# A change to a kernel

A Trainium2 kernel in raw Bass. Each change is traced through the code before it is run; then its result is given, and at the end why.

## The inputs

From the reference program:

~~~python
kernel_name = 'mk_flamingo_gated_d2_seqx_r8_8b016d'
~~~

The reference program's inputs, by name, type and shape:

~~~text
x: float32 [32, 128, 128]
ctx_1024: float32 [32, 77, 128]
g_xattn: float32 [2]
g_ffn: float32 [2]
L0_xattn_Wq: float32 [128, 512]
L0_xattn_Wk: float32 [128, 512]
L0_xattn_Wv: float32 [128, 512]
L0_xattn_Wo: float32 [512, 128]
L0_xattn_bo: float32 [128]
L0_ffn_Wr: float32 [8, 128]
L0_ffn_br: float32 [8]
L0_ffn_Wl1: float32 [8, 128, 512]
L0_ffn_bl1: float32 [8, 512]
L0_ffn_Wl2: float32 [8, 256, 128]
L0_ffn_bl2: float32 [8, 128]
L0_ffn_biases_N: float32 [8]
L1_xattn_Wq: float32 [128, 128]
L1_xattn_bq: float32 [128]
L1_xattn_Wk: float32 [128, 128]
L1_xattn_bk: float32 [128]
L1_xattn_Wv: float32 [128, 128]
L1_xattn_bv: float32 [128]
L1_xattn_Wo: float32 [128, 128]
L1_xattn_bo: float32 [128]
L1_ffn_router_w: float32 [8, 128]
L1_ffn_w1: float32 [8, 128, 256]
L1_ffn_w2: float32 [8, 256, 128]
~~~

## The kernel

This version passes the check below. Parts that the changes do not touch are left out, as marked.

~~~python
from contextlib import ExitStack
import concourse.bass as bass
from concourse import mybir
ALU = mybir.AluOpType
ACT = mybir.ActivationFunctionType
AX = mybir.AxisListType
F32 = mybir.dt.float32
F32R = mybir.dt.float32r
U32 = mybir.dt.uint32
I32 = mybir.dt.int32
P = 128
EPS = 1e-5
PSUM_BANK = 512
PSUM_BANKS = 8
NSEQ, SEQ, D, NKEY = 32, 128, 128, 77
INNER0, NEXP, TWOH0, HID1 = 512, 8, 512, 256
DK0, DK1, NH0, NH1 = 64, 8, 8, 16
UH = 8
DV1 = DK1 + 1
GS = 4
NG = NSEQ // GS
GT = GS * SEQ
GK = GS * NKEY
CTX_ROWS = NSEQ * NKEY
CTX_BLOCKS = (CTX_ROWS + P - 1) // P
FULL_BLOCKS = CTX_ROWS // P
CTX_TAIL = CTX_ROWS - FULL_BLOCKS * P
CTX_SETS = CTX_BLOCKS // GS
ROW1 = 4 * DK1
UNIT_ROWS = UH * NKEY
CHUNKS = (UNIT_ROWS + P - 1) // P
chunk_rows = [min(P, UNIT_ROWS - c * P) for c in range(CHUNKS)]
chunk_key = [c * P % NKEY for c in range(CHUNKS)]
CHUNK_SETS = (range(0, 4), range(4, CHUNKS))
V1_WINDOW = 108
REP = max(k + n for k, n in zip(chunk_key, chunk_rows))
REP_COPIES = (REP + NKEY - 1) // NKEY
U1 = 2 * NSEQ
S_BANK = (0, 1)
PT_BANK = (2, 3)
O_BANK = 4
V_BANK = 6
OY_BANK = 7
MOE_BANK = 7
UP_BANK = (0, 1)
HT_BANK = 2
X_BANK = 3
Y_BANK = (4, 6)
HALVES = 2
HG = NG // HALVES
HT = NSEQ // HALVES
BLOCKS = (2 * HT * P + NEXP * (P - 1)) // P
SPARE = BLOCKS - 2 * HT
REGION = HT * P + P
SLOTS = NEXP * REGION + SPARE * P
LAYER_BLOCKS = HALVES * BLOCKS
XR, YR, GR = 4, 4, 3
AHEAD = 3
N_CONSTANTS = 23
def route_tasks(layer, spacing, lag, steps):
    at = {}
    for g in range(NG):
        u = spacing * g + lag
        chain = [(kind, layer, g) for kind in ("mnorm", "mnormalize", "mturn", "route", "rank", "lead")]
        if g % HG == HG - 1:
            chain += [(kind, layer, g // HG) for kind in ("totals", "blocks", "tails")]
        for t, step in zip(chain, steps[0]):
            at.setdefault(u + step, []).append(t)
        for j, step in enumerate(steps[1]):
            at.setdefault(u + step, []).append(("scatter", layer, g, j))
    return at
def attention0_steps(tasks):
    background = [("ctx", i) for i in range(2, CTX_SETS)] + [("weights1",), ("tables", 0), ("bias_rows",)]
    background += [("expert", 0, e) for e in range(NEXP)] + [("tables", 1)]
    for u in range(NSEQ + 4):
        step = []
        if u < NSEQ:
            ahead = u if u == 0 else u + 1
            if u == 0 or ahead % GS == 0:
                g = ahead // GS + 1
                pending = prepare_attention0(g) if g < NG else []
            left = GS - 1 if u == 0 else GS - ahead % GS
            step.append(("score0", u))
        if 0 <= u - 2 < NSEQ:
            step.append(("weigh0", u - 2))
        if u < NSEQ:
            step.append(("v0", u, 0))
        if 0 <= u - 1 < NSEQ:
            step.append(("turn0", u - 1))
        if u < NSEQ:
            step.append(("v0", u, 1))
            step.append(("divide0", u))
            n = -(-len(pending) // left)
            step += pending[:n]
            pending = pending[n:]
            step.append(("bias0", u))
        step += tasks.get(u, [])
        if background:
            step.append(background.pop(0))
        if u == NSEQ - 1:
            step += [("fetch", i) for i in range(AHEAD)]
        yield step
def attention1_steps(tasks):
    per = 2 * GS
    for u in range(U1 + 5):
        step = []
        if u < U1:
            ahead = u if u == 0 else u + 1
            if u == 0 or ahead % per == 0:
                g = ahead // per + 1
                pending = prepare_attention1(g) if g < NG else []
            left = per - 1 if u == 0 else per - ahead % per
            step.append(("score1", u))
        if 0 <= u - 3 < U1:
            step.append(("weigh1", u - 3))
        if u < U1 and u % per == 0:
            step.append(("v1", u // per))
        if u < U1 and u % 2:
            step.append(("rows1", u // 2, 0))
        if 0 <= u - 2 < U1:
            step.append(("turn1", u - 2))
        if u < U1:
            n = -(-len(pending) // left)
            step += pending[:n]
            pending = pending[n:]
            step.append(("rows1", u // 2, 1) if u % 2 else ("bias1", u // 2))
        if 0 <= u - 4 < U1 and u % 2:
            step.append(("o_turn", (u - 4) // 2))
        if 0 <= u - 5 < U1 and u % 2 == 0:
            step.append(("project", (u - 5) // 2))
        if u < U1:
            step.append(("exp1", u))
        if u % 2 and u // 2 < HT:
            step.append(("gather", 0, HT + u // 2))
        if u % 2 == 0 and 0 <= u // 2 - 2 < HT:
            step.append(("combine", 0, HT + u // 2 - 2))
        step += tasks.get(u, [])
        if u == U1 - 1:
            step += [("fetch", LAYER_BLOCKS + i) for i in range(AHEAD)]
        yield step
def prepare_attention0(g):
    out = [("norm", g)]
    for head in range(NH0):
        out.append(("k0", g, head))
        if head == 2:
            out.append(("normalize", g))
        if head == 5:
            out.append(("xt", g))
    return out
def prepare_attention1(g):
    n = NG + g
    out = [("v1_ones",)] if g == 0 else []
    out += [("norm", n), ("k1", g), ("normalize", n)]
    for j in range(GS):
        out.append(("diag1", g, j))
        if j == 0:
            out.append(("xt", n))
        if j == 1:
            out.append(("q1", g))
    return out
def expert_steps(layer, tasks, begun, after):
    first = layer * LAYER_BLOCKS
    late = [t for u in sorted(tasks) if u >= begun for t in tasks[u]]
    rest = False
    for s in range(LAYER_BLOCKS + 4):
        step = []
        if 0 <= s - 2 < LAYER_BLOCKS:
            step.append(("up", first + s - 2))
        if 0 <= s - 3 < LAYER_BLOCKS:
            step.append(("hturn", first + s - 3))
        if AHEAD <= s + AHEAD < LAYER_BLOCKS:
            step.append(("fetch", first + s + AHEAD))
        if s < LAYER_BLOCKS:
            step.append(("turn", first + s))
        if 0 <= s - 4 < LAYER_BLOCKS:
            step += [("down", first + s - 4), ("store", first + s - 4)]
        if rest:
            rest = False
        elif s >= 5 and late:
            step.append(late.pop(0))
            rest = step[-1][0] != "scatter"
        b = (s - BLOCKS - 6) // 2
        if s % 2 and 0 <= b < HT:
            step.append(("gather", layer, b))
        if s % 2 == 0 and 0 <= b - 2 < HT:
            step.append(("combine", layer, b - 2))
        if s >= BLOCKS - 12 and after:
            step += after.pop(0)
        yield step
def order():
    first = prepare_attention0(0)
    out = [first[0], ("turn_weight", 0), ("turn_weight", 1), ("ctx", 0), ("wqk", 0), ("wqk", 1), ("turn_weight", 2)]
    out += first[1:] + [("wvo", 0), ("wvo", 1), ("ctx", 1), ("gates",)]
    tasks = [route_tasks(0, GS, 6, (range(9), (5, 6, 7, 8))), route_tasks(1, 2 * GS, 13, ((0, 2, 3, 4, 6, 7, 8, 9, 10), (7, 9, 11, 13)))]
    after0 = [[("expert", 1, e)] for e in range(NEXP)] + [[]] * 24 + [[t] for t in prepare_attention1(0)]
    phases = [(attention0_steps(tasks[0]), NSEQ), (expert_steps(0, tasks[0], NSEQ + 4, after0), LAYER_BLOCKS + 2),
              (attention1_steps(tasks[1]), U1 + 1), (expert_steps(1, tasks[1], U1 + 5, []), LAYER_BLOCKS)]
    begun = 0
    for i, (phase, alone) in enumerate(phases):
        after = phases[i + 1][0] if i + 1 < len(phases) else iter(())
        for _ in range(alone - begun):
            out += next(phase)
        begun = 0
        for step in phase:
            out += step
            out += next(after, [])
            begun += 1
        if i + 1 < len(phases):
            out += next(after)
            begun += 1
    last = [(kind, 1, b) for b in range(HT, NSEQ) for kind in ("gather", "combine")]
    return out + last
def flamingo_two_layers(nc, a, out):
    plan = order()
    splits = [t for t in plan if t[0] in ("ctx", "wqk", "wvo", "k0", "xt", "q1", "k1")]
    place = {t: k for k, t in enumerate(splits)}
    split_bank, split_free = [], []
    for k, t in enumerate(splits):
        early = t[0] in ("ctx", "wqk", "wvo", "k0") or (t[0] == "xt" and t[1] < NG)
        split_bank.append((5, 7)[k % 2] if early else 5)
        split_free.append(max((j + 1 for j in range(k) if split_bank[j] == split_bank[k]), default=0))
    def xt_count(n):
        return place["xt", n] + 1
    def bank_read(t):
        if t in place:
            return "split_lo", place[t] + 1
        if t[0] in ("mturn", "route", "rank"):
            return {"mturn": "xm_t", "route": "logits_read", "rank": "rank_read"}[t[0]], t[1] * NG + t[2] + 1
        if t[0] == "totals":
            return "totals_read", t[1] * HALVES + t[2] + 1
        return ("o_t", t[1] + 1) if t[0] == "o_turn" else ("x_attn", NSEQ + t[1] + 1)
    moe_bank_free, last = {}, None
    for t in plan:
        if t[0] in ("mturn", "route", "rank", "totals", "o_turn", "project") or (t in place and split_bank[place[t]] == MOE_BANK):
            moe_bank_free[t] = bank_read(last) if last else ("split_lo", 0)
            last = t
    x_rows = [nc.dram_tensor(f"x_rows{k}", [SLOTS, D], F32, kind="Internal").ap() for k in range(2 * HALVES)]
    y_rows = [nc.dram_tensor(f"y_rows{k}", [BLOCKS * P, D], F32, kind="Internal").ap() for k in range(2 * HALVES)]
    with ExitStack() as stack:
        def sbuf(name, shape, dt=F32):
            return stack.enter_context(nc.sbuf_tensor(name, shape, dt))
        named = {}
        def sem(name):
            if name not in named:
                named[name] = stack.enter_context(nc.semaphore(name))
            return named[name]
        class Waits:
            def __init__(self, eng):
                self.eng, self.passed = eng, {}
            def wait_ge(self, name, n):
                if n > self.passed.get(name, 0):
                    self.passed[name] = n
                    self.eng.wait_ge(sem(name), n)
# ... lines 254 to 263 left out
        wqk_h, wqk_l, wvo_h, wvo_l = (products.enter_context(nc.sbuf_tensor(n, [P, NH0, D], F32R))
# ... lines 265 to 273 left out
        with nc.sbuf_tensor("attention_raw", [P, NEXP, TWOH0], F32) as attention_raw:
            raw = [attention_raw[:, i, :] for i in range(NEXP)]
        with nc.sbuf_tensor("o_both", [P, 2, 2, D], F32) as o_both:
            o_sb, o_t = o_both[:, 0, :, :], o_both[:, 1, :, :]
        up_l = sbuf("up_l", [P, NEXP, TWOH0], F32R)
        with nc.sbuf_tensor("ctx_raw", [P, CTX_BLOCKS, D], F32) as ctx_raw:
            ctx_stage = ctx_raw[:, :, :]
        down = sbuf("down", [P, NEXP, 2, 2, D])
        bias_rows = sbuf("bias_rows", [16, TWOH0], F32R)
        down_bias = sbuf("down_bias", [P, NEXP, D])
        router = [sbuf(f"router{l}", [P, NEXP]) for l in (0, 1)]
# ... lines 285 to 344 left out
        row_of = sbuf("row_of", [P, 2 * HALVES, BLOCKS], I32)
        bias_pick = sbuf("bias_pick", [16, 2 * HALVES, BLOCKS], F32R)
        gathered = sbuf("gathered", [P, GR, 2, D])
        up_raw = sbuf("up_raw", [P, 2, TWOH0])
        experts_only = ExitStack()
        xb_h, xb_l = (experts_only.enter_context(nc.sbuf_tensor(n, [P, 2, P], F32R)) for n in ("xb_h", "xb_l"))
        gate = experts_only.enter_context(nc.sbuf_tensor("gate", [P, 2, HID1], F32))
        hidden = experts_only.enter_context(nc.sbuf_tensor("hidden", [P, 2, HID1], F32))
        hidden_t = experts_only.enter_context(nc.sbuf_tensor("hidden_t", [P, 2, 2, P], F32))
        y_sb = experts_only.enter_context(nc.sbuf_tensor("y_sb", [P, YR, D], F32))
        experts_only.close()
        layer0_only = ExitStack()
        k0_t = layer0_only.enter_context(nc.sbuf_tensor("k0_t", [P, 2, 2, GS, NH0, NKEY], F32R))
        vo0 = layer0_only.enter_context(nc.sbuf_tensor("vo0", [NKEY, 2, NH0, D], F32))
# ... lines 359 to 369 left out
        banks = stack.enter_context(nc.psum_tensor("banks", [P, PSUM_BANKS, PSUM_BANK], F32))
        x_in = x_norm[:, :, :]
        def normal_rows(n):
            return xm[:, 0, :, :] if n == NG else x_norm[:, :, :]
# ... lines 374 to 381 left out
        def seqs(g):
            return range(g * GS, (g + 1) * GS)
        def up_stage(layer, e):
            return up_raw[:, e % 2, 0:TWOH0 if layer == 0 else HID1]
        def prob1_of(u):
            return prob_extra[:, :, :] if u % 3 == 2 else prob[:, u % 3, :, :]
# ... lines 388 to 405 left out
        for t in plan:
            n_v1 += t[0] == "v1"
            v1_before[t] = n_v1
        def of_block(i):
            return i // LAYER_BLOCKS, i // BLOCKS, i % BLOCKS
        def landed(slot, n, ring):
            return 16 * len(range(slot, n, ring))
        block = stack.enter_context(nc.Block())
        @block.sync
        def _(sync):
            w = Waits(sync)
            def load(dst, src, name, scattered=False):
                sync.dma_start(dst, src, allow_slow_non_contiguous=scattered).then_inc(sem("in_" + name), 16)
            load(x_res[:, 0:GS, :], xg[:, 0:GS, :], "x0")
# ... lines 420 to 430 left out
            for i, name in enumerate(("bq", "bk", "bv")):
                load(bqkv1[:, i:i + 1], a[f"L1_xattn_{name}"].rearrange("(p o) -> p o", o=1), "bqkv1", scattered=True)
            w.wait_ge("constants", N_CONSTANTS)
            for k in range(2 * HALVES):
                sync.dma_start(x_rows[k][NEXP * REGION:, :].rearrange("(n p) d -> p n d", p=P),
                               zero[:, :].unsqueeze(1).to_broadcast([P, SPARE, D])).then_inc(sem("spare"), 16)
            def row_register(entry, most):
                return nc.s_assert_within(sync.value_load(entry), 0, most, skip_runtime_bounds_check_because="the table is made of these")
            staged = 0
            def stage(layer, e):
                nonlocal staged
                w.wait_ge("up_split", staged - 1)
                src = (a["L0_ffn_Wl1"] if layer == 0 else a["L1_ffn_w1"])[e]
                sync.dma_start(up_stage(layer, e), src).then_inc(sem(f"in_up_slot{e % 2}"), 16)
                staged += 1
            for t in plan:
                if t[0] == "tables":
# ... lines 448 to 451 left out
                    for half in (0, 1):
                        load(down[:, :, layer, half, :], src[:, half * P:(half + 1) * P, :].rearrange("e p d -> p e d"), f"down{layer}")
                    src = a["L0_ffn_Wr"] if layer == 0 else a["L1_ffn_router_w"]
                    load(router[layer][:, :], src.rearrange("n d -> d n"), f"router{layer}", scattered=True)
                    if layer == 0:
                        for i in (0, 1):
# ... lines 458 to 462 left out
                    stage(layer, 0)
                elif t[0] == "expert" and t[2] + 1 < NEXP:
                    stage(t[1], t[2] + 1)
                elif t[0] == "tails":
# ... lines 467 to 471 left out
                elif t[0] == "fetch":
                    i = t[1]
                    layer, k, s = of_block(i)
                    w.wait_ge("row_of", k + 1)
                    w.wait_ge("spare", 16 * 2 * HALVES)
# ... lines 477 to 482 left out
                    sync.dma_start(x_in[:, i % XR, :], x_rows[k][bass.ds(r, P), :]).then_inc(sem(f"x_in{i % XR}"), 16)
                elif t[0] == "store":
                    i = t[1]
                    layer, k, s = of_block(i)
                    w.wait_ge("y_sb", i + 1)
                    sync.dma_start(y_rows[k][s * P:(s + 1) * P, :], y_sb[:, i % YR, :]).then_inc(sem(f"y_out{i % YR}"), 16)
                elif t[0] == "combine" and t[1] == 1:
                    b = t[2]
                    w.wait_ge("combined", NSEQ + b + 1)
# ... lines 492 to 494 left out
        def _(pe):
            w = Waits(pe)
            def three_pass(to, wh, wl, xh, xl):
                pe.matmul(to, wh, xh, start=True, stop=False)
                pe.matmul(to, wl, xh, start=False, stop=False)
                return pe.matmul(to, wh, xl, start=False, stop=True)
            def split_task(t):
                k = place[t]
# ... lines 503 to 505 left out
                w.wait_ge("split_lo", split_free[k])
                if bank == 5 and v1_before[t]:
                    w.wait_ge("v1_t", v1_before[t])
                if t[0] == "ctx":
# ... lines 510 to 518 left out
                elif t[0] in ("wqk", "wvo"):
# ... lines 520 to 524 left out
                    for blk in range(NH0 // 2):
# ... lines 526 to 528 left out
                        else:
                            left, right = turned_w[2][rows, cols], raw_wo0[rows, blk, :]
                        done = pe.matmul(banks[:, bank, cols], left, right, start=True, stop=True, tile_position=(rows.start, 0))
                elif t[0] == "xt":
                    n = t[1]
# ... lines 534 to 555 left out
            def score0(b):
# ... lines 557 to 559 left out
                w.wait_ge("split_lo", place["k0", g, NH0 - 1] + 1)
                w.wait_ge("shifted", b)
                if b == 0:
                    w.wait_ge("weight_turned_dve", 2)
# ... lines 564 to 568 left out
            def score1(u):
# ... lines 570 to 573 left out
                w.wait_ge("k1_diag", b + 1)
                w.wait_ge("shifted", NSEQ + u)
                w.wait_ge("hidden", LAYER_BLOCKS)
                for i, (q_part, part, k) in enumerate([(0, 0, 0), (0, 0, 1), (0, 1, 0), (0, 1, 1), (1, 0, 0), (1, 0, 1)]):
                    row = ROW1 * (2 * half + k)
# ... lines 579 to 582 left out
            def turn0(b):
                w.wait_ge("divided", b + 1)
                for k in (0, 1):
                    w.wait_ge(f"prob_t{k}", b)
                    for i in range(4):
                        done = pe.transpose(banks[0:NKEY, PT_BANK[k], i * SEQ:(i + 1) * SEQ], prob[:, b % 2, 4 * k + i, :], ident[:, :])
                    done.then_inc(sem("prob_turned"))
            def turn1(u):
                flat = prob1_of(u).rearrange("p h n -> p (h n)")
                w.wait_ge("exp", NSEQ + u + 1)
                w.wait_ge("hidden_t", LAYER_BLOCKS)
                w.wait_ge("xb_lo", LAYER_BLOCKS)
                for k, chunks in enumerate(CHUNK_SETS):
                    w.wait_ge(f"prob_t{k}", NSEQ + u)
                    for c in chunks:
                        done = pe.transpose(banks[0:chunk_rows[c], PT_BANK[k], c % 4 * SEQ:(c % 4 + 1) * SEQ],
                                            flat[:, c * P:c * P + chunk_rows[c]], ident[:, :])
                    done.then_inc(sem("prob_turned"))
            def weigh0(b):
                w.wait_ge("prob_t0", b + 1)
                w.wait_ge("prob_t1", b + 1)
                w.wait_ge("v0", 2 * b + 2)
                w.wait_ge("x_attn", b)
                for head in range(NH0):
                    done = pe.matmul(banks[:, O_BANK, 0:D], prob_t[0:NKEY, b % 2, head, :], vo0[:, b % 2, head, :],
                                     start=head == 0, stop=head == NH0 - 1)
                done.then_inc(sem("pv"))
            def weigh1(u):
# ... lines 611 to 615 left out
                w.wait_ge("o_norm", b)
                w.wait_ge("y_sb", LAYER_BLOCKS)
                for c in range(CHUNKS):
                    rows = chunk_rows[c]
                    first = ((b % 2 * 2 + half) * CHUNKS + c) * width
                    cols = width if (half, c) == (1, CHUNKS - 1) else V1_WINDOW
                    done = pe.matmul(banks[:, O_BANK, half * width:half * width + cols], prob_t[0:rows, u % 2, c, :],
                                     v1_flat[0:rows, first:first + cols], start=c == 0, stop=c == CHUNKS - 1)
                done.then_inc(sem("pv"))
            experts = {}
            def load_expert(i):
                _, k, s = of_block(i)
                w.wait_ge("expert_of", k + 1)
                experts[i] = nc.s_assert_within(pe.value_load(expert_of[0:1, k, s:s + 1]), 0, (NEXP - 1) * TWOH0,
                                                skip_runtime_bounds_check_because="the table is made of these")
            def of_expert(view, i, width):
                return view[:, bass.ds(experts[i], width)]
            for t in plan:
# ... lines 634 to 672 left out
                elif kind == "rows1":
# ... lines 674 to 676 left out
                    w.wait_ge("v1_raw", 2 * b + k)
                    w.wait_ge("y_sb", LAYER_BLOCKS)
                    for c in CHUNK_SETS[k]:
                        done = pe.transpose(banks[0:chunk_rows[c], V_BANK, c % 4 * D:(c % 4 + 1) * D],
                                            rep[:, chunk_key[c]:chunk_key[c] + chunk_rows[c]], ident[:, :])
                    done.then_inc(sem("v1_rows"))
                elif kind == "o_turn":
                    b = t[1]
                    w.wait_ge("o_norm", b + 1)
                    w.wait_ge(*moe_bank_free[t])
                    pe.transpose(banks[:, OY_BANK, 0:P], o_sb[:, b % 2, :], ident[:, :]).then_inc(sem("o_turned"))
                elif kind == "project":
                    b = t[1]
                    w.wait_ge("o_t", b + 1)
                    w.wait_ge("in_wo1", 16)
                    w.wait_ge(*moe_bank_free[t])
                    pe.matmul(banks[:, OY_BANK, 0:D], o_t[:, b % 2, :], wo1[:, :], start=True, stop=True).then_inc(sem("y"))
                elif kind == "mturn":
                    i = t[1] * NG + t[2]
                    w.wait_ge("ident", 2)
                    w.wait_ge("xm", GS * (i + 1))
                    w.wait_ge(*moe_bank_free[t])
                    for j in range(GS):
                        done = pe.transpose(banks[:, MOE_BANK, j * P:(j + 1) * P], xm[:, i % 2, j, :], ident[:, :])
                    done.then_inc(sem("xm_turned"))
                elif kind == "route":
                    layer = t[1]
                    w.wait_ge("xm_t", layer * NG + t[2] + 1)
                    w.wait_ge(f"in_router{layer}", 16)
                    w.wait_ge(*moe_bank_free[t])
                    for j in range(GS):
                        done = pe.matmul(banks[:, MOE_BANK, j * NEXP:(j + 1) * NEXP], xm_t[:, j * P:(j + 1) * P], router[layer][:, :],
                                         start=True, stop=True)
                    done.then_inc(sem("logits"))
                elif kind == "rank":
                    layer, g = t[1:]
                    i = layer * NG + g
                    first = g % HG * GS
                    ranks = banks[:, MOE_BANK, 0:GS * NEXP]
                    w.wait_ge("constants", N_CONSTANTS)
                    w.wait_ge("picked", i + 1)
                    w.wait_ge("counts", GS * (i + 1))
                    w.wait_ge(*moe_bank_free[t])
                    pe.matmul(ranks, earlier[:, :], picked[:, i % 2, :, :].rearrange("p j e -> p (j e)"), start=True, stop=False)
                    pe.matmul(ranks, ones[:, :], counts[:, i // HG % 2, first:first + GS, :].rearrange("p j e -> p (j e)"),
                              start=False, stop=True).then_inc(sem("rank_mm"))
                elif kind == "totals":
                    k = t[1] * HALVES + t[2]
                    w.wait_ge("counts", HT * (k + 1))
                    w.wait_ge(*moe_bank_free[t])
                    pe.matmul(banks[:, MOE_BANK, 0:NEXP], ones[:, :], counts[:, k % 2, HT, :], start=True, stop=True).then_inc(sem("totals_mm"))
                elif kind == "turn":
                    i = t[1]
                    layer = i // LAYER_BLOCKS
                    w.wait_ge(f"x_in{i % XR}", landed(i % XR, i + 1, XR))
                    w.wait_ge("prob_t1", NSEQ + layer * U1)
                    w.wait_ge("xb_lo", i)
                    pe.transpose(banks[:, X_BANK, 0:P], x_in[:, i % XR, :], ident[:, :]).then_inc(sem("x_turned"))
                elif kind == "up":
                    i = t[1]
                    layer, k, s = of_block(i)
                    if i not in experts:
                        load_expert(i)
                    w.wait_ge("up_split", NEXP * (layer + 1))
                    w.wait_ge("shifted", NSEQ + layer * U1)
                    w.wait_ge("hidden", i - 1)
                    w.wait_ge("xb_lo", i + 1)
                    r = i % 2
                    if layer == 0:
                        u = banks[:, UP_BANK[r], :]
                        wh, wl = (of_expert(v[:, :, :].rearrange("p e n -> p (e n)"), i, TWOH0) for v in (up_h, up_l))
                        w.wait_ge("bias_rows", 2)
                        w.wait_ge("bias_pick", k + 1)
                        pe.matmul(u, bias_pick[:, k, s:s + 1].to_broadcast([16, P]), bias_rows[:, :], start=True, stop=False)
                    else:
                        u = banks[:, UP_BANK[r], 0:HID1]
                        flat = up1[:, :, :].rearrange("p e n -> p (e n)")
                        wh, wl = (of_expert(v, i, HID1) for v in (flat, flat[:, HID1:]))
                    pe.matmul(u, xb_h[:, r, :], wh, start=layer == 1, stop=False)
                    pe.matmul(u, xb_l[:, r, :], wh, start=False, stop=False)
                    pe.matmul(u, xb_h[:, r, :], wl, start=False, stop=True).then_inc(sem("up"))
                    if (i + 1) % LAYER_BLOCKS:
                        load_expert(i + 1)
                elif kind == "hturn":
                    i = t[1]
                    w.wait_ge("hidden", i + 1)
                    w.wait_ge("hidden_t", i)
                    w.wait_ge("prob_t0", NSEQ + i // LAYER_BLOCKS * U1)
                    for half in (0, 1):
                        done = pe.transpose(banks[:, HT_BANK, half * P:(half + 1) * P], hidden[:, i % 2, half * P:(half + 1) * P], ident[:, :])
                    done.then_inc(sem("hidden_turned"))
                elif kind == "down":
                    i = t[1]
                    layer = i // LAYER_BLOCKS
                    w.wait_ge("hidden_t", i + 1)
                    w.wait_ge("y_sb", i - 1)
                    w.wait_ge(f"in_down{layer}", 32)
                    if layer == 0:
                        w.wait_ge("x_attn", NSEQ)
                        w.wait_ge("v0", 2 * NSEQ)
                    else:
                        w.wait_ge("o_norm", NSEQ)
                        w.wait_ge("v1_raw", 2 * NSEQ)
                    flat = down[:, :, :, :, :].rearrange("p e l t d -> p (e l t d)")
                    for half in (0, 1):
                        done = pe.matmul(banks[:, Y_BANK[i % 2], 0:D], hidden_t[:, i % 2, half, :],
                                         of_expert(flat[:, (2 * layer + half) * D:], i, D), start=half == 0, stop=half == 1)
                    done.then_inc(sem("y_mm"))
        @block.scalar
        def _(act):
            w = Waits(act)
            def load(dst, src, name):
                act.dma_start(dst, src).then_inc(sem("in_" + name), 16)
            for i in range(CTX_SETS):
                first, last = 4 * i, min(4 * i + 4, FULL_BLOCKS)
                load(ctx_stage[:, first:last, :], ctx_flat[first * P:last * P, :].rearrange("(n p) d -> p n d", p=P), f"ctx{i}")
            load(ctx_stage[0:CTX_TAIL, FULL_BLOCKS, :], ctx_flat[FULL_BLOCKS * P:, :], "ctx_tail")
            load(gates_raw[:, 0:2], a["g_xattn"].partition_broadcast(P), "gates")
            load(gates_raw[:, 2:4], a["g_ffn"].partition_broadcast(P), "gates")
            for t in plan:
                kind = t[0]
                if t in place:
                    src, hi, _ = split_views(t)
                    w.wait_ge("split_mm", place[t] + 1)
                    if kind == "k0" and t[1] >= 2:
                        w.wait_ge("scores", GS * (t[1] - 1))
                    if kind == "q1" and t[1] >= 2:
                        w.wait_ge("scores", NSEQ + 2 * GS * (t[1] - 1))
                    if kind == "k1" and t[1] >= 2:
                        w.wait_ge("k1_diag", GS * (t[1] - 1))
                    if kind in ("q1", "k1"):
                        w.wait_ge("pv", NSEQ)
                        w.wait_ge("in_bqkv1", 48)
                    if kind == "q1" and t[1] == 1:
                        for r in range(YR):
                            w.wait_ge(f"y_out{r}", landed(r, LAYER_BLOCKS, YR))
                    if kind == "xt":
                        n = t[1]
# ... lines 815 to 819 left out
                    if kind in ("q1", "k1"):
                        i = 0 if kind == "q1" else 1
                        done = act.activation(hi, src, ACT.Identity, bias=bqkv1[:, i:i + 1])
                    else:
                        done = act.activation(hi, src, ACT.Copy)
                    done.then_inc(sem("split_hi"))
                elif kind == "turn_weight" and t[1] == 0:
                    w.wait_ge("weight_mm", 1)
                    act.activation(turned_w[0], banks[:, weight_bank[0], :], ACT.Copy).then_inc(sem("weight_turned_act"))
# ... lines 829 to 831 left out
                elif kind == "score0":
                    b = t[1]
                    w.wait_ge("shifted", b + 1)
                    act.activation(prob[:, b % 2, :, :], prob[:, b % 2, :, :], ACT.Exp, scale=DK0 ** -0.5).then_inc(sem("exp"))
                elif kind == "v0":
# ... lines 837 to 849 left out
                elif kind == "exp1":
                    u = t[1]
                    w.wait_ge("shifted", NSEQ + u + 1)
                    act.activation(prob1_of(u), prob1_of(u), ACT.Exp, scale=DK1 ** -0.5).then_inc(sem("exp"))
                elif kind == "turn1":
# ... lines 855 to 861 left out
                elif kind == "v1":
# ... lines 863 to 867 left out
                    act.activation(v1_t[:, :, :, :], banks[:, 5, 0:GK].rearrange("p (j n) -> p j n", n=NKEY).unsqueeze(2)
                                   .to_broadcast([P, GS, REP_COPIES, NKEY]), ACT.Identity, bias=bqkv1[:, 2:3]).then_inc(sem("v1_t"))
                elif kind == "rows1":
                    b, k = t[1:]
# ... lines 872 to 882 left out
                elif kind == "mturn":
                    i = t[1] * NG + t[2]
                    w.wait_ge("xm_turned", i + 1)
                    w.wait_ge("logits", i)
                    w.wait_ge("bias_rows", 2)
                    act.activation(xm_t[:, :], banks[:, MOE_BANK, :], ACT.Copy).then_inc(sem("xm_t"))
                elif kind == "lead":
# ... lines 890 to 893 left out
                elif kind == "turn":
                    i = t[1]
                    w.wait_ge("x_turned", i + 1)
                    w.wait_ge("up", i - 1)
                    w.wait_ge("scores", NSEQ - GS if i < LAYER_BLOCKS else NSEQ + U1)
                    act.activation(xb_h[:, i % 2, :], banks[:, X_BANK, 0:P], ACT.Copy).then_inc(sem("xb_hi"))
                elif kind == "up":
                    i = t[1]
                    w.wait_ge("up", i + 1)
                    if i < LAYER_BLOCKS:
                        w.wait_ge("hidden", i - 1)
                        act.activation(gate[:, i % 2, :], banks[:, UP_BANK[i % 2], 0:HID1], ACT.Silu).then_inc(sem("gate"))
                    else:
                        w.wait_ge("hidden_turned", i - 1)
                        act.activation(hidden[:, i % 2, :], banks[:, UP_BANK[i % 2], 0:HID1], ACT.Gelu).then_inc(sem("hidden"))
                elif kind == "hturn" and t[1] < LAYER_BLOCKS:
                    i = t[1]
                    w.wait_ge("hidden_turned", i + 1)
# ... lines 912 to 914 left out
        def _(dve):
            w = Waits(dve)
            def soften(b_or_u, at, prob_view, turned):
                s_view = banks[:, S_BANK[0]:S_BANK[1] + 1, 0:4 * NKEY].rearrange("p k (s n) -> p k s n", n=NKEY)
                m_view = row_max[:, b_or_u % 2, :].rearrange("p (k s) -> p k s", k=2)
                w.wait_ge("scores", at + 1)
                dve.tensor_reduce(m_view, s_view, AX.X, ALU.max).then_inc(sem("row_max"))
                w.wait_ge("row_max", at + 1)
                w.wait_ge("prob_turned", turned)
                dve.tensor_tensor(prob_view.rearrange("p (k s) n -> p k s n", k=2), s_view,
                                  m_view.unsqueeze(3).to_broadcast([P, 2, 4, NKEY]), ALU.subtract).then_inc(sem("shifted"))
            n_mv = n_route = 0
            for t in plan:
                kind = t[0]
                if t in place:
# ... lines 930 to 936 left out
                    done.then_inc(sem("split_lo"))
                elif kind == "turn_weight" and t[1]:
                    i = t[1]
                    w.wait_ge("weight_mm", i + 1)
# ... lines 941 to 955 left out
                elif kind == "normalize":
# ... lines 957 to 962 left out
                    elif n == NG + 1:
                        w.wait_ge("x_turned", LAYER_BLOCKS)
                    elif n:
                        w.wait_ge("split_mm", xt_count(n - 1))
# ... lines 967 to 977 left out
                elif kind == "divide0":
# ... lines 979 to 983 left out
                    dve.reciprocal(inv_sum[:, b % 2, 0:UH], row_sum[:, b % 2, :]).then_inc(sem("inv_sum"))
                elif kind == "turn0" and t[1] % 4 == 0:
                    b = t[1]
                    w.wait_ge("prob_turned", 2 * b + 2)
                    w.wait_ge("pv", b - 1)
                    dve.tensor_copy(prob_t[0:NKEY, b % 2, 4:8, :].rearrange("p s n -> p (s n)"), banks[0:NKEY, PT_BANK[1], :]).then_inc(sem("prob_t1"))
                elif kind == "weigh0":
# ... lines 991 to 994 left out
                    dve.scalar_tensor_tensor(x_res[:, b, :], banks[:, O_BANK, 0:D], gates[:, 0:1], x_res[:, b, :],
                                             ALU.mult, ALU.add).then_inc(sem("x_attn"))
                elif kind == "weigh1" and t[1] % 2:
                    u = t[1]
                    b = u // 2
# ... lines 1000 to 1004 left out
                    w.wait_ge("o_turned", b - 1)
                    w.wait_ge("up", LAYER_BLOCKS)
                    dve.tensor_tensor(o_sb[:, b % 2, :].rearrange("p (h d) -> p h d", d=DK1), o_view[:, :, 0:DK1],
                                      inv.unsqueeze(2).to_broadcast([P, NH1, DK1]), ALU.mult).then_inc(sem("o_norm"))
                elif kind == "project":
                    b = t[1]
# ... lines 1011 to 1036 left out
                elif kind == "route":
# ... lines 1038 to 1045 left out
                    if layer == 0:
                        bias3 = lambda v: v[:, :].unsqueeze(1).to_broadcast([P, GS, NEXP])
                        rk = ranked[:, s, :, :]
                        w.wait_ge("in_route_bias", 32)
# ... lines 1050 to 1065 left out
                    w.wait_ge("constants", N_CONSTANTS)
                    iota3 = iota8[:, :].unsqueeze(1).to_broadcast([P, GS, NEXP])
                    for n in (0, 1):
                        dve.tensor_tensor(hot[:, i // HG % 2, n, tiles, :], iota3, top_idf[:, s, :, n:n + 1].to_broadcast([P, GS, NEXP]),
                                          ALU.is_equal).then_inc(sem("hot"))
                elif kind == "rank":
# ... lines 1072 to 1076 left out
                    dve.tensor_tensor(rank_row[:, :, :], banks[:, MOE_BANK, 0:GS * NEXP].rearrange("p (j e) -> p j e", e=NEXP),
                                      region[:, :].unsqueeze(1).to_broadcast([P, GS, NEXP]), ALU.add).then_inc(sem("rank_read"))
                    w.wait_ge("rank_read", i + 1)
                    dve.tensor_tensor(rank_hot[:, :, :, :], hot[:, i // HG % 2, :, g % HG * GS:(g % HG + 1) * GS, :], rank_row[:, :, :].unsqueeze(1).to_broadcast([P, 2, GS, NEXP]),
                                      ALU.mult).then_inc(sem("rank_hot"))
                    w.wait_ge("rank_hot", i + 1)
# ... lines 1083 to 1090 left out
                elif kind == "totals":
# ... lines 1092 to 1095 left out
                    dve.tensor_tensor(tail_row[:, k, :], total[:, :], region[:, :], ALU.add).then_inc(sem("tail_row"))
                    dve.tensor_tensor(filled[:, :, :], total[:, :].unsqueeze(2).to_broadcast([P, NEXP, HT]),
                                      block_row[:, 0:HT].unsqueeze(1).to_broadcast([P, NEXP, HT]), ALU.is_gt).then_inc(sem("filled"))
                    w.wait_ge("filled", k + 1)
                    dve.tensor_reduce(n_blocks[:, :], filled[:, :, :], AX.X, ALU.add).then_inc(sem("n_blocks"))
# ... lines 1101 to 1106 left out
                elif kind == "blocks":
                    k = t[1] * HALVES + t[2]
                    over = [P, BLOCKS, NEXP]
                    w.wait_ge("prefix", 4 * (k + 1))
                    dve.tensor_tensor(passed[:, :, :], prefix[:, 3, NEXP:].unsqueeze(1).to_broadcast(over),
                                      block_row[:, :].unsqueeze(2).to_broadcast(over), ALU.is_le).then_inc(sem("passed"))
                    w.wait_ge("passed", k + 1)
                    dve.tensor_reduce(block_e[:, :], passed[:, :, :], AX.X, ALU.add).then_inc(sem("block_e"))
                    w.wait_ge("block_e", k + 1)
                    dve.tensor_tensor(passed[:, :, :], passed[:, :, :], prefix[:, 0, NEXP:].unsqueeze(1).to_broadcast(over),
                                      ALU.mult).then_inc(sem("passed_n"))
                    w.wait_ge("passed_n", k + 1)
# ... lines 1119 to 1121 left out
                    if k < HALVES:
                        dve.tensor_scalar(bias_at[:, k, :], block_e[:, :], float(NEXP - 1), float(D), ALU.min, ALU.mult).then_inc(sem("bias_at"))
                    dve.tensor_scalar(bias_pick[:, k, :], block_e[0:16, :], bias_of[0:16, :], -1.0, ALU.is_equal, ALU.mult).then_inc(sem("bias_pick"))
                    w.wait_ge("block_s", k + 1)
                    dve.tensor_tensor(block_s[:, :], block_row[:, :], block_s[:, :], ALU.subtract).then_inc(sem("block_in"))
# ... lines 1127 to 1133 left out
                    hot_shift = passed[:, 0:2 * HT, :].rearrange("p (n j) e -> p n j e", n=2)
                    dve.tensor_tensor(hot_shift, hot[:, k % 2, :, :, :], shift[:, :].unsqueeze(1).unsqueeze(1).to_broadcast([P, 2, HT, NEXP]),
                                      ALU.mult).then_inc(sem("hot_shift"))
                    w.wait_ge("hot_shift", k + 1)
# ... lines 1138 to 1140 left out
                    dve.tensor_tensor(result_row[:, :, halfs], row[:, :, halfs], row_shift[:, :, :], ALU.add).then_inc(sem("result_row"))
                elif kind == "bias_rows":
                    w.wait_ge("in_up_bias", 32)
                    w.wait_ge("constants", N_CONSTANTS)
                    dve.tensor_copy(bias_rows[:, :], xm_t[0:16, :]).then_inc(sem("bias_rows"))
                    w.wait_ge("bias_rows", 1)
                    dve.scalar_tensor_tensor(bias_rows[:, :], bias_rows[:, :].bitcast(F32), is_rest[0:16, :], xm_t[0:16, :],
                                             ALU.mult, ALU.subtract).then_inc(sem("bias_rows"))
                elif kind == "turn":
                    i = t[1]
                    w.wait_ge("xb_hi", i + 1)
                    dve.tensor_tensor(xb_l[:, i % 2, :], banks[:, X_BANK, 0:P], xb_h[:, i % 2, :].bitcast(F32), ALU.subtract).then_inc(sem("xb_lo"))
                elif kind == "up" and t[1] < LAYER_BLOCKS:
                    i = t[1]
                    w.wait_ge("gate", i + 1)
                    w.wait_ge("hidden_turned", i - 1)
                    dve.tensor_tensor(hidden[:, i % 2, :], banks[:, UP_BANK[i % 2], HID1:], gate[:, i % 2, :], ALU.mult).then_inc(sem("hidden"))
                elif kind == "hturn" and t[1] >= LAYER_BLOCKS:
                    i = t[1]
                    w.wait_ge("hidden_turned", i + 1)
                    w.wait_ge("y_mm", i - 1)
                    dve.tensor_copy(hidden_t[:, i % 2, :, :].rearrange("p t n -> p (t n)"), banks[:, HT_BANK, 0:HID1]).then_inc(sem("hidden_t"))
                elif kind == "down":
                    i = t[1]
                    layer, k, s = of_block(i)
                    dst = y_sb[:, i % YR, :]
                    y = banks[:, Y_BANK[i % 2], 0:D]
# ... lines 1168 to 1189 left out
        def _(pool):
# ... lines 1191 to 1196 left out
            def constant(ins):
                ins.then_inc(sem("constants"))
# ... lines 1199 to 1237 left out
            for t in plan:
# ... lines 1239 to 1255 left out
                elif kind == "divide0":
                    b = t[1]
                    pv = prob[:, b % 2, :, :]
                    w.wait_ge("inv_sum", b + 1)
                    pool.tensor_tensor(pv, pv, inv_sum[:, b % 2, 0:UH].unsqueeze(2).to_broadcast([P, UH, NKEY]), ALU.mult).then_inc(sem("divided"))
                elif kind in ("bias0", "bias1"):
                    layer, b = int(kind[-1]), t[1]
# ... lines 1263 to 1295 left out
                elif kind == "diag1":
# ... lines 1297 to 1301 left out
                    if g == 1:
                        for r in range(YR):
                            w.wait_ge(f"y_out{r}", landed(r, LAYER_BLOCKS, YR))
                    pool.tensor_tensor(k1_diag[g % 2][:, :, j, :, :],
                                       k1_t[:, g % 2, :, j * NKEY:(j + 1) * NKEY].bitcast(F32).unsqueeze(2).to_broadcast([P, 2, 4, NKEY]),
                                       head_mask[:, :].unsqueeze(1).unsqueeze(3).to_broadcast([P, 2, 4, NKEY]), ALU.mult).then_inc(sem("k1_diag"))
                elif kind == "rows1":
                    b, k = t[1:]
                    chunks = CHUNK_SETS[k]
                    rows = chunk_rows[chunks[0]]
                    mask = row_head[0:rows, chunks[0]:chunks[-1] + 1, :].unsqueeze(3).to_broadcast([rows, len(chunks), UH, DK1])
                    w.wait_ge("v1_raw", 2 * b + k + 1)
                    w.wait_ge("pv", NSEQ + 2 * (b - 1))
# ... lines 1315 to 1324 left out
                elif kind == "route":
# ... lines 1326 to 1328 left out
                    s = i % 2
                    first = g % HG * GS
                    w.wait_ge("hot", 2 * i + 2)
                    w.wait_ge("rank_mm", i - 1)
                    one, two = (hot[:, k % 2, n, first:first + GS, :] for n in (0, 1))
                    pool.tensor_tensor(picked[:, s, :, :], one, two, ALU.add).then_inc(sem("picked"))
                    w.wait_ge("picked", i + 1)
                    w.wait_ge("totals_mm", k - 1)
                    for j in range(GS):
                        w.wait_ge("counts", GS * i + j)
                        pool.tensor_tensor(counts[:, k % 2, first + j + 1, :], counts[:, k % 2, first + j, :].bitcast(F32),
                                           picked[:, s, j, :].bitcast(F32), ALU.add).then_inc(sem("counts"))
                    w.wait_ge("hot_s", i - 1)
# ... lines 1342 to 1375 left out
_INS = ["x", "ctx_1024", "g_xattn", "g_ffn",
# ... lines 1377 to 1380 left out
def kernel(**inputs):
# ... lines 1382 to 1384 left out
    from concourse.bass_utils import run_bass_kernel_spmd as _run
    nc = _bacc.Bacc("TRN2", target_bir_lowering=False, num_devices=1)
    arrays, args = {}, {}
    for name in _INS:
        arr = _np.ascontiguousarray(inputs[name])
        arrays[f"in_{name}_dram"] = arr
        args[name] = nc.dram_tensor(f"in_{name}_dram", arr.shape, _mybir.dt.from_np(arr.dtype),
                                    kind="ExternalInput").ap()
    shape = arrays["in_x_dram"].shape
    out = nc.dram_tensor("out_0_dram", shape, _mybir.dt.float32, kind="ExternalOutput").ap()
# ... lines 1395 to 1398 left out
~~~

## The check

Each version is built for the chip and then run in the instruction-level simulator with its race detector on. The run must end, and the outputs must be finite and agree with the reference within bounds. A version can fail by a data race, a semaphore race, a deadlock, NaN or inf, wrong values, a read of memory that it has not written, or a refusal by the build. The simulator fills memory that was never written with NaN and refuses most reads of bytes that still belong to an earlier tile.

## Change 1, to the kernel above

~~~diff
--- before.py
+++ after.py
@@ -162,18 +162,20 @@
     first = layer * LAYER_BLOCKS
     late = [t for u in sorted(tasks) if u >= begun for t in tasks[u]]
     rest = False
-    for s in range(LAYER_BLOCKS + 4):
+    for s in range(LAYER_BLOCKS + 5):
         step = []
-        if 0 <= s - 2 < LAYER_BLOCKS:
-            step.append(("up", first + s - 2))
-        if 0 <= s - 3 < LAYER_BLOCKS:
-            step.append(("hturn", first + s - 3))
+        if layer == 0 and 0 <= s - 2 < LAYER_BLOCKS:
+            step.append(("bias", first + s - 2))
+        if 0 <= s - 4 < LAYER_BLOCKS:
+            step.append(("hturn", first + s - 4))
         if AHEAD <= s + AHEAD < LAYER_BLOCKS:
             step.append(("fetch", first + s + AHEAD))
         if s < LAYER_BLOCKS:
             step.append(("turn", first + s))
-        if 0 <= s - 4 < LAYER_BLOCKS:
-            step += [("down", first + s - 4), ("store", first + s - 4)]
+        if 0 <= s - 2 < LAYER_BLOCKS:
+            step.append(("up", first + s - 2))
+        if 0 <= s - 5 < LAYER_BLOCKS:
+            step += [("down", first + s - 5), ("store", first + s - 5)]
         if rest:
             rest = False
         elif s >= 5 and late:
@@ -193,7 +195,7 @@
     out += first[1:] + [("wvo", 0), ("wvo", 1), ("ctx", 1), ("gates",)]
     tasks = [route_tasks(0, GS, 6, (range(9), (5, 6, 7, 8))), route_tasks(1, 2 * GS, 13, ((0, 2, 3, 4, 6, 7, 8, 9, 10), (7, 9, 11, 13)))]
     after0 = [[("expert", 1, e)] for e in range(NEXP)] + [[]] * 24 + [[t] for t in prepare_attention1(0)]
-    phases = [(attention0_steps(tasks[0]), NSEQ), (expert_steps(0, tasks[0], NSEQ + 4, after0), LAYER_BLOCKS + 2),
+    phases = [(attention0_steps(tasks[0]), NSEQ), (expert_steps(0, tasks[0], NSEQ + 4, after0), LAYER_BLOCKS + 3),
               (attention1_steps(tasks[1]), U1 + 1), (expert_steps(1, tasks[1], U1 + 5, []), LAYER_BLOCKS)]
     begun = 0
     for i, (phase, alone) in enumerate(phases):
@@ -732,6 +734,14 @@
                     w.wait_ge("prob_t1", NSEQ + layer * U1)
                     w.wait_ge("xb_lo", i)
                     pe.transpose(banks[:, X_BANK, 0:P], x_in[:, i % XR, :], ident[:, :]).then_inc(sem("x_turned"))
+                elif kind == "bias":
+                    i = t[1]
+                    _, k, s = of_block(i)
+                    w.wait_ge("bias_rows", 2)
+                    w.wait_ge("bias_pick", k + 1)
+                    w.wait_ge("shifted", NSEQ)
+                    w.wait_ge("hidden", i - 1)
+                    pe.matmul(banks[:, UP_BANK[i % 2], :], bias_pick[:, k, s:s + 1].to_broadcast([16, P]), bias_rows[:, :], start=True, stop=False)
                 elif kind == "up":
                     i = t[1]
                     layer, k, s = of_block(i)
@@ -745,9 +755,6 @@
                     if layer == 0:
                         u = banks[:, UP_BANK[r], :]
                         wh, wl = (of_expert(v[:, :, :].rearrange("p e n -> p (e n)"), i, TWOH0) for v in (up_h, up_l))
-                        w.wait_ge("bias_rows", 2)
-                        w.wait_ge("bias_pick", k + 1)
-                        pe.matmul(u, bias_pick[:, k, s:s + 1].to_broadcast([16, P]), bias_rows[:, :], start=True, stop=False)
                     else:
                         u = banks[:, UP_BANK[r], 0:HID1]
                         flat = up1[:, :, :].rearrange("p e n -> p (e n)")
~~~

### Trace

1. Hunks, in order.
   - `expert_steps`: 83 steps instead of 82. A layer 0 task `("bias", i)` is added. `hturn` moves from lag 3 to 4 and `down`/`store` from lag 4 to 5. `up` stays at lag 2 but now follows `turn`.
   - `order`: the alone count of expert phase 0 goes from `LAYER_BLOCKS + 2` to `+ 3`.
   - PE: a new `bias` branch does one matmul into `UP_BANK[i % 2]` (banks 0/1), with waits on `bias_rows`, `bias_pick`, `shifted` and `hidden`.
   - PE `up`: the bias matmul and its two waits are removed.

2. Sizes. `BLOCKS` = (4096 + 1016)//128 = 39, so `LAYER_BLOCKS` = 78. New step s holds bias(s-2), hturn(s-4), fetch(s+3), turn(s), up(s-2), down/store(s-5). At s=2: bias(0), fetch(5), turn(2), up(0). At s=42: bias(40), hturn(38), turn(42), up(40), down(37). The last down is down(77) at s=82, and `range(83)` includes it.

3. Accumulation group. bias(i) has `start=True, stop=False`. In layer 0, up(i) follows with `start=layer == 1`, which is False, and its last matmul has `stop=True`. Could a `start` between them clear bits in the same bank? Only hturn (bank 2) and turn (bank 3) issue on PE between them, because `order` appends whole steps. The Trainium skill's PSUM page makes the zero region one 2 KiB bank, so banks 0/1 keep their bits. The bias matmul covers all 512 columns and 128 partitions, as before. Layer 1 has no bias task and starts its own group. The question closes.

4. Bank reuse. bias(i) overwrites the bank last used by block i-2. Its readers are the gate activation and the DVE multiply into `hidden`. The multiply waits `gate`, i-1 for that block, then increments `hidden` to i-1. The new branch has `w.wait_ge("hidden", i - 1)`. Bias(40) waits 39, which is block 38's increment. For i=0 and 1 the last reader is attention softening, covered by `w.wait_ge("shifted", NSEQ)`. Both waits that guarded the bank now precede its first write.

5. Bias operands. `bias_rows` is final at semaphore 2 and `bias_pick[:, k]` at k+1; both waits moved with the matmul. The k=1 table comes from the late `blocks` task. Late tasks pop from s=5 with at most one rest step each, some 15 to 20 tasks, finishing near s=30; bias(39) is at s=41. No cycle arises there. The matmul carries no increment, but ACT waits `up`, on the later matmul of the same bank, and the TensorE page says matmuls complete in program order.

6. turn before up. PE turn(i+2) waits `xb_lo` >= i+2, meaning block i+1 was read out of bank 3. ACT turn(i+2) waits `w.wait_ge("up", i - 1)` with index i+2, so up(i) must finish, and up(i) now sits after turn(i+2) on PE. Is there a cycle? PE turn(i+2) needs `xb_lo` only of i+1, which needs up(i-1), issued in the preceding step. Then up(i) needs `xb_lo` >= i+1 and `hidden` >= i-1, both earlier. ACT turn(i+2) then proceeds, and ACT up(i) follows it. First trip: turn(2) needs xb_lo 2, from turns 0 and 1, whose ACT waits are non-positive on `up`. Last: turn(77) precedes up(75), and ACT turn(77) waits up 76, which up(75) supplies. No cycle. The overwrite of `xb_h[i % 2]` remains behind up(i), and `xb_l` behind `xb_hi`.

7. hidden at the longer lag. In the step of block i: hturn(i-2), then up(i). Slot i%2 still holds block i-2 until it is transposed. The DVE multiply waits `hidden_turned` >= i-1, i.e. hturn(i-2), already ahead on PE. In layer 1 the Gelu has the same wait, again with hturn(i-2) earlier. Two slots suffice, with no slack. PE hturn(i-2) waits `hidden` i-1, produced two steps back, so it is met.

8. hidden_t and Y banks. hidden_t(s-4) reuses the slot of block s-6; in layer 1 the printed wait is `y_mm` >= (s-4)-1 = s-5, that is down(s-6), issued in step s-1. The layer 0 ACT lines are left out; the needed down is also one step back, so such a wait would be met. PE hturn waits `hidden_t` >= s-4, whose producer hturn(s-5) is a step back. down(s-5) waits `hidden_t` >= s-4, likewise met, and `y_sb` >= s-6, from down(s-7). The Y bank alternation is unchanged.

9. Expert registers. After up(i), `load_expert(i + 1)` runs, then down(i-3) uses `experts[i-3]`. Five values are live rather than four. `expert_of[0:1, k, s:s+1]` is keyed by k and the dict keeps every entry, so down still picks its own expert. One more live register is a small growth; the Trainium skill does not give the register limit.

10. DMA rings. fetch(s+3) needs slot (s-1)%4, freed by turn(s-1) in the step before. Store order on sync is unchanged. The first gather is at s=45; its half needs store(38), now at s=43 rather than 42, still ahead. Layer 1's last combine within the expert steps is (80-45)//2-2 = 15 at s=80, and s=81, 82 add none.

11. Phase seams. Attention 0 overlaps expert steps 0 to 3 and then takes step 4, so begun = 5. Expert phase 0 runs to s=80 alone, leaving s=81 (hturn(77), down(76)) and s=82 (down(77)). Formerly s=80 and 81 held exactly those PE tasks. Attention 1 step 0 follows s=81, and step 1, with gather(0,16) and the first diag1(1,0), follows store(77). So pool's `y_out` waits are met. score1 waits `hidden` 78, whose up(77) is at s=79. PE order across the seam is therefore the same. score1's remaining lines are left out and not needed.

12. Aliased SBUF. `experts_only` takes 1024×2 + 2048×4 = 10240 bytes, within slot 0 of `k0_t` (19712 bytes). xb writes still wait scores NSEQ-GS, which covers group 6, the last even one. gate, hidden, hidden_t and y_sb are written after these on dependent chains, at the same step or later than before. At layer 1, up(78) still follows weigh1(63) on PE, since that is in attention step 66 and up(78) follows step 67.

13. Other engines. `kind in ("bias0", "bias1")` does not match "bias", nor does `kind == "bias_rows"`, so the printed branches ignore the new task. `splits` and the MOE bank list do not contain it.

14. Weighing. No fault was found. The riskiest new access is the bias write into bank i%2 ahead of hturn and turn, closed by `w.wait_ge("hidden", i - 1)` and `w.wait_ge("shifted", NSEQ)`. The riskiest ordering is turn ahead of up, closed by turn needing `xb_lo` only of the preceding block. The remaining doubt is in left-out waits and the extra live register. The forecast is a pass.

Verdict before the run: it passes the check (chance of passing: 90 in 100).

### Result

The version passed the check. It also gave the right result on a Trainium2 chip.

## Why change 1 passed

A near version deadlocked:

~~~text
DeadlockException: Deadlock detected!
simulate(): machine quiescent with 22 timeline(s) still parked — deadlock:
  core 0 I-1019: parked on SemWait { wait: SyncWait { sync_type: semaphore, id: 140, ant_name: Some("y_sb"), wait_mode: sem_ge_imm, wait_value: Some(78), wait_reg: None }, receive_overhead_ns: 0 }
  core 0 I-11737: parked on SemWait { wait: SyncWait { sync_type: semaphore, id: 193, ant_name: Some("v1_rows"), wait_mode: sem_ge_imm, wait_value: Some(1), wait_reg: None }, receive_overhead_ns: 8 }
[cut]
~~~

From that version to this one:

~~~diff
--- before.py
+++ after.py
@@ -196,5 +196,5 @@
     tasks = [route_tasks(0, GS, 6, (range(9), (5, 6, 7, 8))), route_tasks(1, 2 * GS, 13, ((0, 2, 3, 4, 6, 7, 8, 9, 10), (7, 9, 11, 13)))]
     after0 = [[("expert", 1, e)] for e in range(NEXP)] + [[]] * 24 + [[t] for t in prepare_attention1(0)]
-    phases = [(attention0_steps(tasks[0]), NSEQ), (expert_steps(0, tasks[0], NSEQ + 4, after0), LAYER_BLOCKS + 2),
+    phases = [(attention0_steps(tasks[0]), NSEQ), (expert_steps(0, tasks[0], NSEQ + 4, after0), LAYER_BLOCKS + 3),
               (attention1_steps(tasks[1]), U1 + 1), (expert_steps(1, tasks[1], U1 + 5, []), LAYER_BLOCKS)]
     begun = 0
~~~

The easiest place to break is the seam between expert phase 0 and attention 1. PE's `rows1` branch has `w.wait_ge("y_sb", LAYER_BLOCKS)`, 78, and `("rows1", 0, 0)` sits in attention 1 step 1. The last `y_sb` increment belongs to block 77, whose `down` matmul also runs on PE, now at s=82. Program order must put that `down` first.

Expert steps 0 to 4 are already issued when the phase begins. With `LAYER_BLOCKS + 3` = 81, steps 5 to 80 run alone. Then come s=81, attention step 0, s=82, attention step 1: `down(77)` is ahead of `rows1`.

With `LAYER_BLOCKS + 2`, steps 5 to 79 run alone. The order becomes 80, 0, 81, 1, 82, 2, so PE reaches `rows1` first and waits for a result that needs its own later `down(77)`. The message fits: one instruction is parked on `y_sb` >= 78, which both PE's `rows1` and sync's `store(77)` wait for, and one on `v1_rows` >= 1, likely ACT's consumer of the transposes. The message names no engines and the list is cut, so it does not show which of the two `y_sb` waits is listed; both would be parked in this deadlock.

The deciding rule comes from the code: a wait cannot be met by work behind it in its own queue. Before the change, lag 4 put `down(77)` at s=81, so `+ 2` was enough.

The trace in hindsight. The forecast was right. Step 11 decided it: it counts s=81 and s=82 left over and puts attention step 1 after `store(77)`, which is the needed order. It ties that order to pool's `y_out` waits and never names PE's `y_sb` wait in `rows1`; step 14 ranks two other risks.

False is step 5: "some 15 to 20 tasks, finishing near s=30". The late list holds 14, three scatters of group 6 plus seven chain tasks and four scatters of group 7. `blocks` falls at s=20 and the last scatter at s=25, so the conclusion stands.

Step 8 leaned in part on ACT lines left out. The pass settles that doubt for the simulator, and the correct chip run fits the extra live register of step 9.

To carry over. When a pipeline stage is given a longer lag, recount how many steps run before the next phase is interleaved, and check each same-engine wait for the earlier phase's final count against the position of the last producer.
